# Attention kernel: PSUM pools merged into one ring of two-bank tiles, with a rebuilt prologue, conditioning projection, AV/row-sum stage and pipeline order

A Trainium2 kernel in Tile, reviewed for correctness before it was run.

## The reference

~~~python
import numpy as np
import jax
import jax.numpy as jnp
def _softmax(x, axis=-1):
    return jax.nn.softmax(x, axis=axis)
def _gelu(x):
    return jax.nn.gelu(x, approximate=True)
def _silu(x):
    return jax.nn.silu(x)
def _sigmoid(x):
    return jax.nn.sigmoid(x)
def _layernorm(x, axis=-1, eps=1e-05):
    m = jnp.mean(x, axis=axis, keepdims=True)
    v = jnp.var(x, axis=axis, keepdims=True)
    return (x - m) / jnp.sqrt(v + eps)
def _scatter_add(tgt, idx, src, axis=0):
    return tgt.at[idx].add(src)
def _segment_sum(src, seg, n):
    return jax.ops.segment_sum(src, seg, n)
kernel_name = 'mk_cond_resid_d1_seqx_r2_6301cc'
def setup_inputs(seed: int=0):
    np.random.seed(seed)
    _w = jnp.asarray
    def _rec_inputs():
        import jax
        import jax.numpy as jnp
        _rk = jax.random.key(seed)
        x = -0.0002928 + 1 * jax.random.normal(jax.random.fold_in(_rk, 1), (8, 512, 512), jnp.float32)
        _lenS = 512 - jax.random.randint(jax.random.fold_in(_rk, 7), (8,), 0, max(1, 512 // 4) + 1, jnp.int32)
        _lenS2 = 512 - jax.random.randint(jax.random.fold_in(_rk, 8), (8,), 0, max(1, 512 // 4) + 1, jnp.int32)
        cond_1024 = 0.0061147 + 1.02565 * jax.random.normal(jax.random.fold_in(_rk, 11), (8, 512), jnp.float32)
        return (x, cond_1024)
    x, cond_1024 = _rec_inputs()
    def _L0_cond_setup():
        import jax, jax.numpy as jnp
        import numpy as np
        D_MODEL = 512
        NUM_HEADS = 16
        HEAD_DIM = D_MODEL // NUM_HEADS
        def _split_heads(t):
            B, S, _ = t.shape
            return t.reshape(B, S, NUM_HEADS, HEAD_DIM).transpose(0, 2, 1, 3)
        key = jax.random.key(seed)
        ks = jax.random.split(key, 8)
        B, S = (4, 512)
        scale = 1.0 / np.sqrt(D_MODEL)
        return {'x': jax.random.normal(ks[0], (B, S, D_MODEL), jnp.float32), 'tokens': jax.random.normal(ks[1], (B, 1, D_MODEL), jnp.float32), 'Wq': jax.random.normal(ks[2], (D_MODEL, D_MODEL), jnp.float32) * scale, 'bq': jnp.zeros((D_MODEL,), jnp.float32), 'Wk': jax.random.normal(ks[3], (D_MODEL, D_MODEL), jnp.float32) * scale, 'bk': jnp.zeros((D_MODEL,), jnp.float32), 'Wv': jax.random.normal(ks[4], (D_MODEL, D_MODEL), jnp.float32) * scale, 'bv': jnp.zeros((D_MODEL,), jnp.float32)}
    _L0_cond_all = _L0_cond_setup()
    _L0_cond_in = {k: v for k, v in _L0_cond_all.items() if k in ('Wq', 'bq', 'Wk', 'bk', 'Wv', 'bv')}
    del _L0_cond_all
    return {'x': x, 'cond_1024': cond_1024, 'L0_cond_Wq': _L0_cond_in['Wq'], 'L0_cond_bq': _L0_cond_in['bq'], 'L0_cond_Wk': _L0_cond_in['Wk'], 'L0_cond_bk': _L0_cond_in['bk'], 'L0_cond_Wv': _L0_cond_in['Wv'], 'L0_cond_bv': _L0_cond_in['bv']}
def reference(x, cond_1024, L0_cond_Wq, L0_cond_bq, L0_cond_Wk, L0_cond_bk, L0_cond_Wv, L0_cond_bv):
    import jax
    import jax.numpy as jnp
    def _L0_cond_ref(x, tokens, Wq, bq, Wk, bk, Wv, bv):
        import jax, jax.numpy as jnp
        import numpy as np
        D_MODEL = 512
        NUM_HEADS = 16
        HEAD_DIM = D_MODEL // NUM_HEADS
        def _split_heads(t):
            B, S, _ = t.shape
            return t.reshape(B, S, NUM_HEADS, HEAD_DIM).transpose(0, 2, 1, 3)
        Q = _split_heads(x @ Wq.T + bq)
        K = _split_heads(x @ Wk.T + bk)
        V = _split_heads(x @ Wv.T + bv)
        tQ = _split_heads(tokens @ Wq.T + bq)
        tK = _split_heads(tokens @ Wk.T + bk)
        cQ = Q + tQ
        cK = K + tK
        scores = jnp.einsum('bhqd,bhkd->bhqk', cQ, cK) / jnp.sqrt(jnp.float32(HEAD_DIM))
        attn = jax.nn.softmax(scores, axis=-1)
        out = jnp.einsum('bhqk,bhkd->bhqd', attn, V)
        B, H, S, hd = out.shape
        return out.transpose(0, 2, 1, 3).reshape(B, S, D_MODEL)
    x = x + _L0_cond_ref(x, cond_1024[:, None, :], L0_cond_Wq, L0_cond_bq, L0_cond_Wk, L0_cond_bk, L0_cond_Wv, L0_cond_bv)
    return x
_drawn_inputs = setup_inputs
def setup_inputs(seed=0):
    import zlib
    import numpy as np
    out = dict(_drawn_inputs(seed))
    spreads = {'L0_cond_bq': (0.0, 0.38), 'L0_cond_bk': (0.0, 0.8), 'L0_cond_bv': (0.0, 0.1)}
    factors = {}
    for name, (base, spread) in spreads.items():
        noise = np.random.default_rng([zlib.crc32(name.encode()), seed]).standard_normal(out[name].shape)
        drawn = base * np.exp(spread * noise) if base else spread * noise
        out[name] = jnp.asarray(drawn.astype(out[name].dtype))
    for name, factor in factors.items():
        out[name] = (out[name] * factor).astype(out[name].dtype)
    return out
~~~

## The kernel before

This version passed the check below.

~~~python
import math
from contextlib import ExitStack
import concourse.bass as bass
import concourse.tile as tile
from concourse import mybir
from concourse.masks import make_identity
from concourse._compat import with_exitstack
F32 = mybir.dt.float32
BF16 = mybir.dt.bfloat16
AF = mybir.ActivationFunctionType
ALU = mybir.AluOpType
AX = mybir.AxisListType
@with_exitstack
def kernel_body(
    ctx: ExitStack,
    tc: tile.TileContext,
    x: bass.AP,
    cond: bass.AP,
    Wq: bass.AP,
    bq: bass.AP,
    Wk: bass.AP,
    bk: bass.AP,
    Wv: bass.AP,
    bv: bass.AP,
    out: bass.AP,
):
    nc = tc.nc
    P = 128
    B, S, D = x.shape
    HD = 32
    H = D // HD
    G = D // P
    HG = P // HD
    NP = HG // 2
    NS = S // P
    NC = D // P
    SCALE = 1.0 / math.sqrt(HD)
    T = B * G
    const = ctx.enter_context(tc.tile_pool(name="const", bufs=1))
    stage = ctx.enter_context(tc.tile_pool(name="stage", bufs=2))
    xp = ctx.enter_context(tc.tile_pool(name="xp", bufs=3))
    xtp = ctx.enter_context(tc.tile_pool(name="xtp", bufs=2))
    qkp = ctx.enter_context(tc.tile_pool(name="qkp", bufs=4))
    ep = ctx.enter_context(tc.tile_pool(name="ep", bufs=8))
    accp = ctx.enter_context(tc.tile_pool(name="accp", bufs=4))
    op = ctx.enter_context(tc.tile_pool(name="op", bufs=2))
    ps_s = ctx.enter_context(tc.tile_pool(name="ps_s", bufs=3, space=bass.MemoryType.PSUM))
    ps_mm = ctx.enter_context(tc.tile_pool(name="ps_mm", bufs=1, space=bass.MemoryType.PSUM))
    ps_av = ctx.enter_context(tc.tile_pool(name="ps_av", bufs=1, space=bass.MemoryType.PSUM))
    def bank(name, dt=F32):
        return ps_mm.tile([P, 512], dt, tag="mm", name=name)
    def pair(name):
        return ps_s.tile([P, 2, 512], F32, tag="s", name=name)
    xs = {}
    def load_x(b):
        if b < B:
            xs[b] = xp.tile([P, NS, D], F32, tag="x", name=f"x_{b}")
            xv = x[b].rearrange("(c p) d -> p c d", p=P)
            for c in range(0, NS, 2):
                nc.sync.dma_start(xs[b][:, c : c + 2, :], xv[:, c : c + 2, :])
    ws = {}
    def load_w(n, w):
        ws[n] = stage.tile([P, NC, D], F32, tag="w", name=f"w_{n}")
        wv = w.rearrange("(c p) d -> p c d", p=P)
        for c in range(0, NC, 2):
            nc.scalar.dma_start(ws[n][:, c : c + 2, :], wv[:, c : c + 2, :])
    load_x(0)
    load_w("q", Wq)
    load_w("k", Wk)
    cond_sb = const.tile([B, D], F32, tag="cond", name="cond_sb")
    nc.sync.dma_start(cond_sb, cond)
    bqk = const.tile([P, 2, NC], F32, tag="bqk", name="bqk")
    nc.sync.dma_start(bqk[:, 0, :], bq.rearrange("(c p) -> p c", p=P))
    nc.sync.dma_start(bqk[:, 1, :], bk.rearrange("(c p) -> p c", p=P))
    bv_row = const.tile([1, D], F32, tag="bv_row", name="bv_row")
    nc.sync.dma_start(bv_row, bv.rearrange("(o d) -> o d", o=1))
    load_x(1)
    ident = const.tile([P, P], F32, tag="ident", name="ident")
    make_identity(nc, ident)
    identb = const.tile([P, P], BF16, tag="identb", name="identb")
    nc.vector.tensor_copy(identb, ident)
    ones = const.tile([P, P], F32, tag="ones", name="ones")
    nc.vector.memset(ones, 1.0)
    onesb = const.tile([P, P], BF16, tag="onesb", name="onesb")
    nc.vector.memset(onesb, 1.0)
    split = []
    for i in range(2):
        m = const.tile([P, NS, HG, HD], BF16, tag=f"split{i}", name=f"split{i}")
        nc.vector.memset(m, 0.0)
        split.append(m)
    vs = [const.tile([P, NS, D], F32, tag=f"v{i}", name=f"v{i}") for i in range(2)]
    wT = {}
    def transpose_w(n):
        wT[n] = const.tile([P, NC, D], F32, tag=f"wT{n}", name=f"wT_{n}")
        for c2 in range(0, NC, 2):
            pt = pair(f"pw_{n}_{c2}")
            for i in range(2):
                for dc in range(NC):
                    nc.tensor.transpose(
                        pt[:, i, dc * P : (dc + 1) * P],
                        ws[n][:, dc, (c2 + i) * P : (c2 + i + 1) * P],
                        ident,
                    )
            if c2:
                nc.vector.tensor_copy(wT[n][:, c2 : c2 + 2, :], pt)
            else:
                nc.scalar.copy(wT[n][:, c2 : c2 + 2, :], pt)
    xT = {}
    def transpose_x(n):
        b, sc = divmod(n, NS)
        if b >= B:
            return
        if sc == 0:
            xT[b] = xtp.tile([P, NC, S], F32, tag="xT", name=f"xT_{b}")
        pt = bank(f"px_{n}")
        for cc in range(NC):
            nc.tensor.transpose(
                pt[:, cc * P : (cc + 1) * P], xs[b][:, sc, cc * P : (cc + 1) * P], ident
            )
        nc.scalar.copy(
            xT[b][:, :, sc * P : (sc + 1) * P], pt.rearrange("p (c s) -> p c s", c=NC)
        )
    qkT = {}
    open_bank = {}
    def project_qk(t, n, half):
        if t >= T:
            return
        b, g = divmod(t, G)
        i = "qk".index(n)
        if half == 0:
            open_bank[n] = bank(f"p{n}_{t}")
        pt = open_bank[n]
        for cc in range(2 * half, 2 * half + 2):
            nc.tensor.matmul(
                pt,
                wT[n][:, cc, g * P : (g + 1) * P],
                xT[b][:, cc, :],
                start=(cc == 0),
                stop=(cc == NC - 1),
            )
        if half:
            o = qkp.tile([P, S], F32, tag=n, name=f"{n}T_{t}")
            nc.scalar.activation(o, pt, AF.Identity, bias=tok[:, i * NC + g, b : b + 1])
            qkT[n, t] = o
    def project_v(n, half):
        b, sc = divmod(n, NS)
        if b >= B:
            return
        if half == 0:
            open_bank["v"] = bank(f"pv_{n}")
        pt = open_bank["v"]
        for cc in range(2 * half, 2 * half + 2):
            nc.tensor.matmul(
                pt,
                xT[b][:, cc, sc * P : (sc + 1) * P],
                wT["v"][:, cc, :],
                start=(cc == 0),
                stop=(cc == NC - 1),
            )
        if half:
            nc.vector.tensor_tensor(vs[b % 2][:, sc, :], pt, bvb, ALU.add)
    nmax = {}
    def row_max(t, qc):
        if t >= T:
            return
        if qc == 0:
            nmax[t] = op.tile([P, NS, HG, 1], F32, tag="nmax", name=f"nmax_{t}", bufs=3)
        ps = [pair(f"pm_{t}_{qc}_{pr}") for pr in range(NP)]
        for j in range(HG):
            r = slice(j * HD, (j + 1) * HD)
            nc.tensor.matmul(
                ps[j // 2][:, j % 2, :],
                qkT["q", t][r, qc * P : (qc + 1) * P],
                qkT["k", t][r, :],
                start=True,
                stop=True,
            )
        for pr in range(NP):
            nc.vector.tensor_reduce(
                nmax[t][:, qc, pr * 2 : pr * 2 + 2, 0], ps[pr], AX.X, ALU.max, negate=True
            )
    def split_max(t):
        if t >= T:
            return
        m, sp = nmax.pop(t), split[t % 2]
        rest = op.tile([P, NS, HG, 1], F32, tag="rest", name=f"rest_{t}")
        nc.vector.tensor_copy(sp[:, :, :, 0:1], m)
        nc.vector.tensor_tensor(rest, m, sp[:, :, :, 0:1], ALU.subtract)
        nc.vector.tensor_copy(sp[:, :, :, 1:2], rest)
        nc.vector.tensor_tensor(sp[:, :, :, 2:3], rest, sp[:, :, :, 1:2], ALU.subtract)
    maxT = {}
    def transpose_max(t):
        if t >= T:
            return
        pt = bank(f"pmt_{t}", BF16)
        for qc in range(NS):
            nc.tensor.transpose(
                pt[:, qc * P : (qc + 1) * P],
                split[t % 2][:, qc, :, :].rearrange("p h e -> p (h e)"),
                identb,
            )
        maxT[t] = op.tile([P, S], BF16, tag="maxT", name=f"maxT_{t}")
        nc.scalar.copy(maxT[t], pt)
    es = {}
    acc = {}
    def exponentials(t, kc):
        st = [pair(f"st_{t}_{kc}_{pr}") for pr in range(NP)]
        for j in range(HG):
            r = slice(j * HD, (j + 1) * HD)
            nc.tensor.matmul(
                st[j // 2][:, j % 2, :],
                qkT["k", t][r, kc * P : (kc + 1) * P],
                qkT["q", t][r, :],
                start=True,
                stop=False,
            )
        for j in range(HG):
            r = slice(j * HD, j * HD + 3)
            nc.tensor.matmul(
                st[j // 2][:, j % 2, :], onesb[r, :], maxT[t][r, :], start=False, stop=True
            )
        for pr in range(NP):
            e = ep.tile([P, 2, S], F32, tag="e", name=f"e_{t}_{kc}_{pr}")
            nc.scalar.activation(e, st[pr], AF.Exp, scale=SCALE)
            es[t, kc, pr] = e
            if kc == 1:
                acc[t, pr] = accp.tile([P, 2, S], F32, tag="acc", name=f"acc_{t}_{pr}")
                nc.gpsimd.tensor_tensor(acc[t, pr], es[t, 0, pr], e, ALU.add)
            elif kc > 1:
                nc.gpsimd.tensor_tensor(acc[t, pr], acc[t, pr], e, ALU.add)
    av, oT, sT = {}, {}, {}
    def times_v(t, kc):
        if t < 0:
            return
        b, g = divmod(t, G)
        if kc == 0:
            av[t] = ps_av.tile([P, S], F32, tag="av", name=f"av_{t}")
        for j in range(HG):
            nc.tensor.matmul(
                av[t][j * HD : (j + 1) * HD, :],
                vs[b % 2][:, kc, (g * HG + j) * HD : (g * HG + j + 1) * HD],
                es[t, kc, j // 2][:, j % 2, :],
                start=(kc == 0),
                stop=(kc == NS - 1),
            )
        if kc == NS - 1:
            oT[t] = op.tile([P, S], F32, tag="oT", name=f"oT_{t}")
            nc.vector.tensor_copy(oT[t], av.pop(t))
    def sums(t):
        if t < 0:
            return
        pt = bank(f"psum_{t}")
        for j in range(HG):
            nc.tensor.matmul(
                pt[j * HD : (j + 1) * HD, :],
                ones[:, :HD],
                acc[t, j // 2][:, j % 2, :],
                start=True,
                stop=True,
            )
        sT[t] = op.tile([P, S], F32, tag="sT", name=f"sT_{t}")
        nc.scalar.copy(sT[t], pt)
    def finish(t):
        if t < 0:
            return
        b, g = divmod(t, G)
        pt = pair(f"po_{t}")
        for i, o in enumerate((sT.pop(t), oT.pop(t))):
            for qc in range(NS):
                nc.tensor.transpose(
                    pt[:, i, qc * P : (qc + 1) * P], o[:, qc * P : (qc + 1) * P], ident
                )
        rec = op.tile([P, NS, HG, 1], F32, tag="rec", name=f"rec_{t}")
        pv = pt.rearrange("p i (c h e) -> p i c h e", c=NS, h=HG)
        nc.vector.reciprocal(rec, pv[:, 0, :, :, 0:1])
        res = op.tile([P, NS, P], F32, tag="res", name=f"res_{t}")
        nc.vector.tensor_tensor(
            res.rearrange("p c (h e) -> p c h e", h=HG),
            pv[:, 1],
            rec.broadcast_to([P, NS, HG, HD]),
            ALU.mult,
        )
        y = op.tile([P, NS, P], F32, tag="y", name=f"y_{t}")
        nc.gpsimd.tensor_tensor(y, res, xs[b][:, :, g * P : (g + 1) * P], ALU.add)
        nc.sync.dma_start(
            out[b].rearrange("(c p) d -> p c d", p=P)[:, :, g * P : (g + 1) * P], y
        )
    for n in range(NS):
        transpose_x(n)
    transpose_w("q")
    transpose_w("k")
    load_w("v", Wv)
    pc = bank("pcond")
    for cc in range(NC):
        nc.tensor.transpose(
            pc[:, cc * B : (cc + 1) * B], cond_sb[:, cc * P : (cc + 1) * P], ident[:B, :B]
        )
    condT = const.tile([P, NC, B], F32, tag="condT", name="condT")
    nc.vector.tensor_copy(condT.rearrange("p c b -> p (c b)"), pc[:, : NC * B])
    pt_tok = pair("ptok")
    for i, n in enumerate("qk"):
        for dc in range(NC):
            for cc in range(NC):
                nc.tensor.matmul(
                    pt_tok[:, i, dc * B : (dc + 1) * B],
                    wT[n][:, cc, dc * P : (dc + 1) * P],
                    condT[:, cc, :],
                    start=(cc == 0),
                    stop=(cc == NC - 1),
                )
    b1 = bqk.unsqueeze(3).broadcast_to([P, 2, NC, B])
    tok0 = const.tile([P, 2, NC, B], F32, tag="tok0", name="tok0")
    tok1 = const.tile([P, 2, NC, B], F32, tag="tok", name="tok")
    nc.vector.tensor_tensor(
        tok0, pt_tok[:, :, : NC * B].rearrange("p i (c b) -> p i c b", b=B), b1, ALU.add
    )
    nc.vector.tensor_tensor(tok1, tok0, b1, ALU.add)
    tok = tok1.rearrange("p i c b -> p (i c) b")
    for t in range(2):
        for n in "qk":
            for half in range(2):
                project_qk(t, n, half)
        if t == 0:
            for qc in range(NS):
                row_max(0, qc)
            split_max(0)
    pb = bank("pbv")
    nc.tensor.matmul(pb, ones[0:1, :], bv_row, start=True, stop=True)
    bvb = const.tile([P, D], F32, tag="bvb", name="bvb")
    nc.vector.tensor_copy(bvb, pb)
    transpose_w("v")
    transpose_max(0)
    for n in range(NS):
        for half in range(2):
            project_v(n, half)
    row_max(1, 0)
    for n in range(NS, NS + 2):
        transpose_x(n)
    for t in range(T + 1):
        live = t < T
        if live:
            exponentials(t, 0)
        project_qk(t + 2, "q", 0)
        row_max(t + 1, 1)
        project_qk(t + 2, "q", 1)
        times_v(t - 1, NS - 1)
        sums(t - 1)
        if live:
            exponentials(t, 1)
        project_qk(t + 2, "k", 0)
        row_max(t + 1, 2)
        project_qk(t + 2, "k", 1)
        if live:
            times_v(t, 0)
        finish(t - 1)
        if t % G == 0 and live:
            load_x(t // G + 2)
        if live:
            exponentials(t, 2)
        project_v(t + NS, 0)
        row_max(t + 1, 3)
        split_max(t + 1)
        project_v(t + NS, 1)
        if live:
            times_v(t, 1)
        if live:
            exponentials(t, 3)
            times_v(t, 2)
        transpose_x(t + NS + 2)
        row_max(t + 2, 0)
        transpose_max(t + 1)
_INS = [
    "x", "cond_1024", "L0_cond_Wq", "L0_cond_bq", "L0_cond_Wk", "L0_cond_bk", "L0_cond_Wv",
    "L0_cond_bv",
]
_OUTS = [((8, 512, 512), "float32")]
def kernel(**inputs):
    import numpy as _np
    import concourse.bacc as _bacc
    import concourse.tile as _tile
    from concourse import mybir as _mybir
    from concourse.bass_utils import run_bass_kernel_spmd as _run
    nc = _bacc.Bacc("TRN2", target_bir_lowering=False, num_devices=1)
    arrays, args = {}, []
    for name in _INS:
        a = _np.ascontiguousarray(inputs[name])
        arrays[f"in_{name}_dram"] = a
        args.append(nc.dram_tensor(f"in_{name}_dram", a.shape, _mybir.dt.from_np(a.dtype), kind="ExternalInput").ap())
    for i, (shape, dtype) in enumerate(_OUTS):
        dt = _mybir.dt.from_np(_np.dtype(dtype))
        args.append(nc.dram_tensor(f"out_{i}_dram", shape, dt, kind="ExternalOutput").ap())
    with _tile.TileContext(nc) as tc:
        kernel_body(tc, *args)
    r = _run(nc, [arrays], core_ids=[0])
    got = tuple(r.results[0][f"out_{i}_dram"] for i in range(len(_OUTS)))
    return got[0]
~~~

## The change

The three PSUM pools become one ring of four two-bank tiles, so any stage can use any free pair of banks. The AV product and the row sums of a head group share one pair and leave in a single copy. The conditioning projection uses wide matmuls in four column tiles, followed by transposes and one reduction. AV work moves a full trip behind the exponentials, and the last group sums its exponentials on TensorE, which shortens the start and the tail.

~~~diff
--- before.py
+++ after.py
@@ -40,18 +40,14 @@
     stage = ctx.enter_context(tc.tile_pool(name="stage", bufs=2))
     xp = ctx.enter_context(tc.tile_pool(name="xp", bufs=3))
     xtp = ctx.enter_context(tc.tile_pool(name="xtp", bufs=2))
     qkp = ctx.enter_context(tc.tile_pool(name="qkp", bufs=4))
-    ep = ctx.enter_context(tc.tile_pool(name="ep", bufs=8))
-    accp = ctx.enter_context(tc.tile_pool(name="accp", bufs=4))
+    ep = ctx.enter_context(tc.tile_pool(name="ep", bufs=13))
+    accp = ctx.enter_context(tc.tile_pool(name="accp", bufs=3))
     op = ctx.enter_context(tc.tile_pool(name="op", bufs=2))
-    ps_s = ctx.enter_context(tc.tile_pool(name="ps_s", bufs=3, space=bass.MemoryType.PSUM))
-    ps_mm = ctx.enter_context(tc.tile_pool(name="ps_mm", bufs=1, space=bass.MemoryType.PSUM))
-    ps_av = ctx.enter_context(tc.tile_pool(name="ps_av", bufs=1, space=bass.MemoryType.PSUM))
-    def bank(name, dt=F32):
-        return ps_mm.tile([P, 512], dt, tag="mm", name=name)
+    ring = ctx.enter_context(tc.tile_pool(name="ring", bufs=4, space=bass.MemoryType.PSUM))
     def pair(name):
-        return ps_s.tile([P, 2, 512], F32, tag="s", name=name)
+        return ring.tile([P, 2, 512], F32, tag="s", name=name)
     xs = {}
     def load_x(b):
         if b < B:
             xs[b] = xp.tile([P, NS, D], F32, tag="x", name=f"x_{b}")
@@ -63,13 +59,13 @@
         ws[n] = stage.tile([P, NC, D], F32, tag="w", name=f"w_{n}")
         wv = w.rearrange("(c p) d -> p c d", p=P)
         for c in range(0, NC, 2):
             nc.scalar.dma_start(ws[n][:, c : c + 2, :], wv[:, c : c + 2, :])
+    cond_sb = const.tile([B, D], F32, tag="cond", name="cond_sb")
+    nc.sync.dma_start(cond_sb, cond)
     load_x(0)
     load_w("q", Wq)
     load_w("k", Wk)
-    cond_sb = const.tile([B, D], F32, tag="cond", name="cond_sb")
-    nc.sync.dma_start(cond_sb, cond)
     bqk = const.tile([P, 2, NC], F32, tag="bqk", name="bqk")
     nc.sync.dma_start(bqk[:, 0, :], bq.rearrange("(c p) -> p c", p=P))
     nc.sync.dma_start(bqk[:, 1, :], bk.rearrange("(c p) -> p c", p=P))
     bv_row = const.tile([1, D], F32, tag="bv_row", name="bv_row")
@@ -87,8 +83,10 @@
     for i in range(2):
         m = const.tile([P, NS, HG, HD], BF16, tag=f"split{i}", name=f"split{i}")
         nc.vector.memset(m, 0.0)
         split.append(m)
+    condT = const.tile([P, NC, HD], F32, tag="condT", name="condT")
+    nc.vector.memset(condT, 0.0)
     vs = [const.tile([P, NS, D], F32, tag=f"v{i}", name=f"v{i}") for i in range(2)]
     wT = {}
     def transpose_w(n):
         wT[n] = const.tile([P, NC, D], F32, tag=f"wT{n}", name=f"wT_{n}")
@@ -105,61 +103,51 @@
                 nc.vector.tensor_copy(wT[n][:, c2 : c2 + 2, :], pt)
             else:
                 nc.scalar.copy(wT[n][:, c2 : c2 + 2, :], pt)
     xT = {}
-    def transpose_x(n):
+    def transpose_x(n, pt):
         b, sc = divmod(n, NS)
         if b >= B:
             return
         if sc == 0:
             xT[b] = xtp.tile([P, NC, S], F32, tag="xT", name=f"xT_{b}")
-        pt = bank(f"px_{n}")
         for cc in range(NC):
             nc.tensor.transpose(
                 pt[:, cc * P : (cc + 1) * P], xs[b][:, sc, cc * P : (cc + 1) * P], ident
             )
         nc.scalar.copy(
             xT[b][:, :, sc * P : (sc + 1) * P], pt.rearrange("p (c s) -> p c s", c=NC)
         )
     qkT = {}
-    open_bank = {}
-    def project_qk(t, n, half):
+    def project_qk(t, n, pt):
         if t >= T:
             return
         b, g = divmod(t, G)
         i = "qk".index(n)
-        if half == 0:
-            open_bank[n] = bank(f"p{n}_{t}")
-        pt = open_bank[n]
-        for cc in range(2 * half, 2 * half + 2):
+        for cc in range(NC):
             nc.tensor.matmul(
                 pt,
                 wT[n][:, cc, g * P : (g + 1) * P],
                 xT[b][:, cc, :],
                 start=(cc == 0),
                 stop=(cc == NC - 1),
             )
-        if half:
-            o = qkp.tile([P, S], F32, tag=n, name=f"{n}T_{t}")
-            nc.scalar.activation(o, pt, AF.Identity, bias=tok[:, i * NC + g, b : b + 1])
-            qkT[n, t] = o
-    def project_v(n, half):
+        o = qkp.tile([P, S], F32, tag=n, name=f"{n}T_{t}")
+        nc.scalar.activation(o, pt, AF.Identity, bias=tok[:, i, g, b : b + 1])
+        qkT[n, t] = o
+    def project_v(n, pt):
         b, sc = divmod(n, NS)
         if b >= B:
             return
-        if half == 0:
-            open_bank["v"] = bank(f"pv_{n}")
-        pt = open_bank["v"]
-        for cc in range(2 * half, 2 * half + 2):
+        for cc in range(NC):
             nc.tensor.matmul(
                 pt,
                 xT[b][:, cc, sc * P : (sc + 1) * P],
                 wT["v"][:, cc, :],
                 start=(cc == 0),
                 stop=(cc == NC - 1),
             )
-        if half:
-            nc.vector.tensor_tensor(vs[b % 2][:, sc, :], pt, bvb, ALU.add)
+        nc.vector.tensor_tensor(vs[b % 2][:, sc, :], pt, bvb, ALU.add)
     nmax = {}
     def row_max(t, qc):
         if t >= T:
             return
@@ -191,17 +179,17 @@
     maxT = {}
     def transpose_max(t):
         if t >= T:
             return
-        pt = bank(f"pmt_{t}", BF16)
+        pt = ring.tile([P, 2, 1024], BF16, tag="s", name=f"pmt_{t}")
         for qc in range(NS):
             nc.tensor.transpose(
-                pt[:, qc * P : (qc + 1) * P],
+                pt[:, 0, qc * P : (qc + 1) * P],
                 split[t % 2][:, qc, :, :].rearrange("p h e -> p (h e)"),
                 identb,
             )
         maxT[t] = op.tile([P, S], BF16, tag="maxT", name=f"maxT_{t}")
-        nc.scalar.copy(maxT[t], pt)
+        nc.scalar.copy(maxT[t], pt[:, 0, :S])
     es = {}
     acc = {}
     def exponentials(t, kc):
         st = [pair(f"st_{t}_{kc}_{pr}") for pr in range(NP)]
@@ -222,154 +210,177 @@
         for pr in range(NP):
             e = ep.tile([P, 2, S], F32, tag="e", name=f"e_{t}_{kc}_{pr}")
             nc.scalar.activation(e, st[pr], AF.Exp, scale=SCALE)
             es[t, kc, pr] = e
+            if t == T - 1:
+                continue
             if kc == 1:
                 acc[t, pr] = accp.tile([P, 2, S], F32, tag="acc", name=f"acc_{t}_{pr}")
                 nc.gpsimd.tensor_tensor(acc[t, pr], es[t, 0, pr], e, ALU.add)
             elif kc > 1:
                 nc.gpsimd.tensor_tensor(acc[t, pr], acc[t, pr], e, ALU.add)
-    av, oT, sT = {}, {}, {}
-    def times_v(t, kc):
-        if t < 0:
-            return
+    def times_v(t, kc, pt):
         b, g = divmod(t, G)
-        if kc == 0:
-            av[t] = ps_av.tile([P, S], F32, tag="av", name=f"av_{t}")
         for j in range(HG):
             nc.tensor.matmul(
-                av[t][j * HD : (j + 1) * HD, :],
+                pt[j * HD : (j + 1) * HD, :],
                 vs[b % 2][:, kc, (g * HG + j) * HD : (g * HG + j + 1) * HD],
                 es[t, kc, j // 2][:, j % 2, :],
                 start=(kc == 0),
                 stop=(kc == NS - 1),
             )
-        if kc == NS - 1:
-            oT[t] = op.tile([P, S], F32, tag="oT", name=f"oT_{t}")
-            nc.vector.tensor_copy(oT[t], av.pop(t))
-    def sums(t):
-        if t < 0:
-            return
-        pt = bank(f"psum_{t}")
+    def times_ones(of, pt, start, stop):
         for j in range(HG):
             nc.tensor.matmul(
                 pt[j * HD : (j + 1) * HD, :],
                 ones[:, :HD],
-                acc[t, j // 2][:, j % 2, :],
-                start=True,
-                stop=True,
-            )
-        sT[t] = op.tile([P, S], F32, tag="sT", name=f"sT_{t}")
-        nc.scalar.copy(sT[t], pt)
+                of[j // 2][:, j % 2, :],
+                start=start,
+                stop=stop,
+            )
+    oT = {}
+    def leave(t, pt):
+        oT[t] = op.tile([P, 2, S], F32, tag="oT", name=f"oT_{t}")
+        nc.vector.tensor_copy(oT[t], pt)
+    def weighted(t):
+        if t < 0:
+            return
+        pt = pair(f"av_{t}")
+        for kc in range(NS):
+            times_v(t, kc, pt[:, 0, :])
+        times_ones([acc[t, pr] for pr in range(NP)], pt[:, 1, :], True, True)
+        leave(t, pt)
     def finish(t):
         if t < 0:
             return
         b, g = divmod(t, G)
         pt = pair(f"po_{t}")
-        for i, o in enumerate((sT.pop(t), oT.pop(t))):
+        o = oT.pop(t)
+        for i in (1, 0):
             for qc in range(NS):
                 nc.tensor.transpose(
-                    pt[:, i, qc * P : (qc + 1) * P], o[:, qc * P : (qc + 1) * P], ident
+                    pt[:, i, qc * P : (qc + 1) * P], o[:, i, qc * P : (qc + 1) * P], ident
                 )
         rec = op.tile([P, NS, HG, 1], F32, tag="rec", name=f"rec_{t}")
         pv = pt.rearrange("p i (c h e) -> p i c h e", c=NS, h=HG)
-        nc.vector.reciprocal(rec, pv[:, 0, :, :, 0:1])
+        nc.vector.reciprocal(rec, pv[:, 1, :, :, 0:1])
         res = op.tile([P, NS, P], F32, tag="res", name=f"res_{t}")
         nc.vector.tensor_tensor(
             res.rearrange("p c (h e) -> p c h e", h=HG),
-            pv[:, 1],
+            pv[:, 0],
             rec.broadcast_to([P, NS, HG, HD]),
             ALU.mult,
         )
         y = op.tile([P, NS, P], F32, tag="y", name=f"y_{t}")
-        nc.gpsimd.tensor_tensor(y, res, xs[b][:, :, g * P : (g + 1) * P], ALU.add)
+        last = nc.vector if t == T - 1 else nc.gpsimd
+        last.tensor_tensor(y, res, xs[b][:, :, g * P : (g + 1) * P], ALU.add)
         nc.sync.dma_start(
             out[b].rearrange("(c p) d -> p c d", p=P)[:, :, g * P : (g + 1) * P], y
         )
-    for n in range(NS):
-        transpose_x(n)
-    transpose_w("q")
-    transpose_w("k")
-    load_w("v", Wv)
-    pc = bank("pcond")
+    tok = const.tile([P, 2, NC, B], F32, tag="tok", name="tok")
+    def condition(i):
+        n = "qk"[i]
+        pt = pair(f"ptok_{n}")
+        for cc in range(NC):
+            nc.tensor.matmul(
+                pt[cc * HD : (cc + 1) * HD, 0, :], condT[:, cc, :], wT[n][:, cc, :]
+            )
+        part = const.tile([P, D], F32, tag=f"part{n}", name=f"part_{n}")
+        nc.vector.tensor_copy(part, pt[:, 0, :])
+        for dc in range(NC):
+            nc.tensor.transpose(
+                pt[:, 1, dc * P : (dc + 1) * P], part[:, dc * P : (dc + 1) * P], ident
+            )
+        sum4 = const.tile([P, NC, B], F32, tag=f"sum4{n}", name=f"sum4_{n}")
+        nc.vector.tensor_reduce(
+            sum4,
+            pt[:, 1, :].rearrange("p (d c e) -> p d e c", d=NC, c=NC)[:, :, 0:B, :],
+            AX.X,
+            ALU.add,
+        )
+        b1 = bqk[:, i, :].unsqueeze(2).broadcast_to([P, NC, B])
+        nc.vector.tensor_tensor(sum4, sum4, b1, ALU.add)
+        nc.vector.tensor_tensor(tok[:, i], sum4, b1, ALU.add)
+    def both(one, two):
+        pt = pair(f"both_{id(one)}")
+        one(pt[:, 0, :])
+        two(pt[:, 1, :])
+    pc = pair("pcond")
     for cc in range(NC):
         nc.tensor.transpose(
-            pc[:, cc * B : (cc + 1) * B], cond_sb[:, cc * P : (cc + 1) * P], ident[:B, :B]
-        )
-    condT = const.tile([P, NC, B], F32, tag="condT", name="condT")
-    nc.vector.tensor_copy(condT.rearrange("p c b -> p (c b)"), pc[:, : NC * B])
-    pt_tok = pair("ptok")
-    for i, n in enumerate("qk"):
-        for dc in range(NC):
-            for cc in range(NC):
-                nc.tensor.matmul(
-                    pt_tok[:, i, dc * B : (dc + 1) * B],
-                    wT[n][:, cc, dc * P : (dc + 1) * P],
-                    condT[:, cc, :],
-                    start=(cc == 0),
-                    stop=(cc == NC - 1),
-                )
-    b1 = bqk.unsqueeze(3).broadcast_to([P, 2, NC, B])
-    tok0 = const.tile([P, 2, NC, B], F32, tag="tok0", name="tok0")
-    tok1 = const.tile([P, 2, NC, B], F32, tag="tok", name="tok")
-    nc.vector.tensor_tensor(
-        tok0, pt_tok[:, :, : NC * B].rearrange("p i (c b) -> p i c b", b=B), b1, ALU.add
+            pc[:, 0, cc * B : (cc + 1) * B], cond_sb[:, cc * P : (cc + 1) * P], ident[:B, :B]
+        )
+    nc.vector.tensor_copy(
+        condT[:, :, 0:B], pc[:, 0, : NC * B].rearrange("p (c b) -> p c b", b=B)
     )
-    nc.vector.tensor_tensor(tok1, tok0, b1, ALU.add)
-    tok = tok1.rearrange("p i c b -> p (i c) b")
-    for t in range(2):
-        for n in "qk":
-            for half in range(2):
-                project_qk(t, n, half)
-        if t == 0:
-            for qc in range(NS):
-                row_max(0, qc)
-            split_max(0)
-    pb = bank("pbv")
-    nc.tensor.matmul(pb, ones[0:1, :], bv_row, start=True, stop=True)
+    for n in range(0, NS, 2):
+        px = pair(f"px_{n}")
+        transpose_x(n, px[:, 0, :])
+        transpose_x(n + 1, px[:, 1, :])
+    transpose_w("q")
+    condition(0)
+    pq = pair("pqk_0")
+    project_qk(0, "q", pq[:, 0, :])
+    transpose_w("k")
+    condition(1)
+    project_qk(0, "k", pq[:, 1, :])
+    load_w("v", Wv)
+    pq = pair("pqk_1")
+    project_qk(1, "q", pq[:, 0, :])
+    row_max(0, 0)
+    project_qk(1, "k", pq[:, 1, :])
+    row_max(0, 1)
+    pb = pair("pbv")
+    nc.tensor.matmul(pb[:, 0, :], ones[0:1, :], bv_row, start=True, stop=True)
     bvb = const.tile([P, D], F32, tag="bvb", name="bvb")
-    nc.vector.tensor_copy(bvb, pb)
+    nc.vector.tensor_copy(bvb, pb[:, 0, :])
     transpose_w("v")
+    row_max(0, 2)
+    pv0 = pair("pv_0")
+    project_v(0, pv0[:, 0, :])
+    row_max(0, 3)
+    split_max(0)
+    project_v(1, pv0[:, 1, :])
     transpose_max(0)
-    for n in range(NS):
-        for half in range(2):
-            project_v(n, half)
+    pv0 = pair("pv_2")
+    project_v(2, pv0[:, 0, :])
     row_max(1, 0)
-    for n in range(NS, NS + 2):
-        transpose_x(n)
-    for t in range(T + 1):
-        live = t < T
-        if live:
-            exponentials(t, 0)
-        project_qk(t + 2, "q", 0)
+    px = pair("px_4")
+    transpose_x(NS, px[:, 0, :])
+    transpose_x(NS + 1, px[:, 1, :])
+    for t in range(T):
+        exponentials(t, 0)
         row_max(t + 1, 1)
-        project_qk(t + 2, "q", 1)
-        times_v(t - 1, NS - 1)
-        sums(t - 1)
-        if live:
-            exponentials(t, 1)
-        project_qk(t + 2, "k", 0)
+        if t + 2 < T:
+            pt = pair(f"pq_{t}")
+            project_qk(t + 2, "q", pt[:, 0, :])
+            transpose_x(t + NS + 2, pt[:, 1, :])
+        exponentials(t, 1)
         row_max(t + 1, 2)
-        project_qk(t + 2, "k", 1)
-        if live:
-            times_v(t, 0)
-        finish(t - 1)
-        if t % G == 0 and live:
-            load_x(t // G + 2)
-        if live:
-            exponentials(t, 2)
-        project_v(t + NS, 0)
+        weighted(t - 1)
+        exponentials(t, 2)
         row_max(t + 1, 3)
         split_max(t + 1)
-        project_v(t + NS, 1)
-        if live:
-            times_v(t, 1)
-        if live:
-            exponentials(t, 3)
-            times_v(t, 2)
-        transpose_x(t + NS + 2)
+        if t + 2 < T:
+            pt = pair(f"pk_{t}")
+            project_qk(t + 2, "k", pt[:, 0, :])
+        finish(t - 1)
+        if t % G == 0:
+            load_x(t // G + 2)
+        exponentials(t, 3)
         row_max(t + 2, 0)
+        if t + 3 < T:
+            pt = pair(f"pv_{t}")
+            project_v(t + 3, pt[:, 0, :])
         transpose_max(t + 1)
+    pt = pair(f"av_{T - 1}")
+    for kc in range(NS):
+        times_v(T - 1, kc, pt[:, 0, :])
+        times_ones(
+            [es[T - 1, kc, pr] for pr in range(NP)], pt[:, 1, :], kc == 0, kc == NS - 1
+        )
+    leave(T - 1, pt)
+    finish(T - 1)
 _INS = [
     "x", "cond_1024", "L0_cond_Wq", "L0_cond_bq", "L0_cond_Wk", "L0_cond_bk", "L0_cond_Wv",
     "L0_cond_bv",
 ]
~~~

## The check

The check is the build for the chip, then a run in the instruction-level simulator with its race detector on. The run must end, and the outputs must be finite and agree with the reference within bounds. The ways it can end:

A. it passes
B. a data race: two accesses to the same memory (SBUF, PSUM or DRAM) that nothing orders, a PSUM bank conflict among them
C. a semaphore race: a wait that different increments can meet, or an increment or clear that is not ordered with a wait and can change what the wait sees
D. deadlock or hang: instructions wait on each other for ever, whether the build finds the cycle, the simulator stops, or the run times out
E. NaN or inf turns up in an output or on the way
F. wrong values: finite, but they differ from the reference by more than the check allows
G. a read of memory that was never written or still holds another tile's data, or an access out of bounds
H. the build refuses the kernel: no space, an operand or instruction that the hardware rules do not allow, or a check of the builder such as low-precision accumulation
I. the chip stops the program with an error

## The review, before the run

**PSUM capacity.** The ring holds 4 tiles of 4096 B per partition, exactly eight banks. The BF16 `[P, 2, 1024]` tile has the same size, and each 512-column output stays in one bank.

**Ring order.** The prologue holds at most three pairs at once: `pqk_1` or `pv_0` across a `row_max` that takes two. In the loop every pair is drained by ScalarE or VectorE work that needs no later pair. No cycle found.

**`e` slots.** `weighted(t - 1)` follows `exponentials(t, 1)`, so 8 + 4 = 12 tiles are live. `e(t,2,0)` takes slot 13, and `e(t,2,1)` waits for `weighted(t - 1)`, whose PE work and ring tile come earlier. Safe.

**`acc` slots.** Two old and two new sums want three slots. The first write of `acc[t, 1]` waits for a slot until `times_ones` of t-1 has read its operands. Those need only the kc=3 adds of t-1, which are earlier in GpSimd order. A wait, not a cycle.

**Trip counts.**
- `project_v` covers 0..2 before the loop and 3..31 inside it. Chunk 4b+3 is made in trip 4b, and `weighted(4b)` reads it in trip 4b+1.
- `vs[b % 2]` is overwritten from trip 4b+5, after `weighted(4b+3)` in trip 4b+4.
- `transpose_x` has reached chunk t+5 before `project_qk(t + 2)` needs it. `xT[b+2]` starts in trip 4b+2, after the last reader of `xT[b]`.
- `load_x` reuses the oldest x slot after the matching `finish`.

**Conditioning.** `condT` is zeroed, then its first B columns of each chunk are filled. Four 32-row outputs cover all 128 partitions, so `part` is fully written. The view `"p (d c e) -> p d e c"` reduced over c gives `cond @ W.T` per (d, b), and the bias is added twice as the reference requires. The matmul omits `start`/`stop`; defaults are presumably a complete group, a small risk.

**AV and sums.** These use separate banks. Each head owns a quadrant, so its `start` clears only its own written bits. For T-1, `kc == 0` and `kc == NS - 1` bracket the sum and no `acc` is read. `finish` swaps indices consistently: sums in 1, values in 0.

**SBUF space, the least trusted place.** Bytes per partition, all pools open together:
- const: cond 2048, bqk 32, bv_row 2048, identities and ones 1536, split 2048, condT 512, v 16384, wT 24576, bvb 2048, tok 256, `part` 2×2048, `sum4` 2×128. Total 55840. The short tiles `[B, D]` and `[1, D]` still reserve their bytes on every partition.
- stage 16384, xp 24576, xtp 16384, qkp 16384.
- ep 13×4096 = 53248, accp 3×4096 = 12288.
- op: nmax 192, rest 128, maxT 2048, oT 8192, rec 128, res 4096, y 4096. Total 18880.

The sum is 213984 B. The Trainium skill's SBUF page gives 224 KiB active on trn2 less 16 KiB of DMA-descriptor scratch, about 208 KiB or 212992 B. The request is 992 B too large.

The old version summed to 193120 B and fitted easily. The new buffers in `ep` and `accp` alone would give 209504 B, which also fits. The extra 4480 B of constants, mostly the two `part_{n}` tiles, carries it over. Nothing closes a pool early or lets tags share space. Only a limit about 1 KiB looser than documented would save it.

**Numerics.** The max split and exponent scaling are unchanged, and fp32 accumulation is kept.

Chances: A 28%, B 1%, C 1%, D 4%, E 1%, F 2%, G 1%, H 61%, I 1%.

Forecast: H

## The result

The version was refused by the build.

~~~text
ValueError: Not enough space for pool "op" with 18.4375 kb per partition, max_allocated=0 in MemoryType.SB. There was 17.3125 kb per partition left
  Pool allocated at kernel.py:46
  line 404, in kernel: kernel_body(tc, *args)
~~~

## The repair

A later version passed the same check. Against the failing version:

~~~diff
--- before.py
+++ after.py
@@ -270,11 +270,10 @@
             rec.broadcast_to([P, NS, HG, HD]),
             ALU.mult,
         )
-        y = op.tile([P, NS, P], F32, tag="y", name=f"y_{t}")
         last = nc.vector if t == T - 1 else nc.gpsimd
-        last.tensor_tensor(y, res, xs[b][:, :, g * P : (g + 1) * P], ALU.add)
+        last.tensor_tensor(res, res, xs[b][:, :, g * P : (g + 1) * P], ALU.add)
         nc.sync.dma_start(
-            out[b].rearrange("(c p) d -> p c d", p=P)[:, :, g * P : (g + 1) * P], y
+            out[b].rearrange("(c p) d -> p c d", p=P)[:, :, g * P : (g + 1) * P], res
         )
     tok = const.tile([P, 2, NC, B], F32, tag="tok", name="tok")
     def condition(i):
~~~

## Why

**The fault.** The SBUF pools together ask for more bytes per partition than the builder has. The message reports no illegal instruction and no wrong ordering.

**What grew.**
- `ep` went from `bufs=8` to `bufs=13` at 4096 B each, which adds 20480 B.
- `accp` went from `bufs=4` to `bufs=3` at 4096 B each, which gives back 4096 B.
- `const` gained two `part` tiles `[P, D]` in F32 (4096 B) and two `sum4` tiles (256 B). `condT` widened from B to HD columns (384 B more), and `tok0` was dropped (256 B less). The net is 4480 B.

The old request was 193120 B, so the new one is 193120 + 16384 + 4480 = 213984 B.

**How the message arises.** `op` is the last SBUF pool opened, so it is the one refused, although its own size did not change. The old `oT` and `sT` tags (2 × 2048 B each) became one `oT` tag of 2 × 4096 B.

Its tags are nmax 192, rest 128, maxT 2048, oT 8192, rec 128, res 4096 and y 4096, which sum to 18880 B. That is exactly the message's `18.4375 kb`.

The pools opened before it sum to 195104 B:
- const 55840
- stage 16384
- xp 24576
- xtp 16384
- qkp 16384
- ep 53248
- accp 12288

The message gives `17.3125 kb per partition left`, which is 17728 B, so `op` is short by 1152 B. The growth in `ep` and `accp` alone would have totalled 209504 B. By the limit the message implies, 195104 + 17728 = 212832 B, that would have fitted. The added constants carried it over.

**The repair.** It deletes the tile `y = op.tile([P, NS, P], F32, tag="y", name=f"y_{t}")`, so two slots of 2048 B go. `op` becomes 14784 B, or 14.4375 KiB, which fits in 17728 B with 2944 B spare. The cure is real: the space is no longer requested.

The other two edited lines follow from that deletion. `last.tensor_tensor(res, res, ...)` adds the residual in place, element for element over one shape, and the output DMA now reads `res`. Tile orders the multiply into `res`, the add and the DMA by their accesses to the same tile. The two `res` slots are now held until the output DMA has read them, as the `y` slots were before. Every line of the repair belongs to this fault.

The repair leaves the PSUM ring, the 13 `ep` slots, the three `acc` slots and the new pipeline order untouched. Since the repaired version passed, none of these fails the check in that version.

**Not settled.** The implied limit is 160 B below the documented 208 KiB (212992 B). Nothing shown says what takes those 160 B. Other savings, such as `ep` with `bufs=12` (4096 B less), would also fit by the same arithmetic, but were not run.

## On a chip

The build refused the kernel, so nothing reached a chip. The Trainium skill's SBUF page gives trn2 224 KiB per partition less a 16 KiB descriptor scratch, and the 213984 B requested would not fit beside that scratch. What such an overlap would do to this kernel is not shown; the DMAs its text issues go out from sync and scalar, not from GpSimd, whose descriptor rings the scratch holds.

## The review in hindsight

The review was right, and the step that decided it was adding up every pool instead of looking only at the changed ones: "The sum is 213984 B." Its figure of 18880 B for `op` matches the tool's 18.4375 kb exactly. It also saw that the changes to `ep` and `accp` alone would still have fitted and that the added constants, mostly the `part_{n}` tiles, tipped the balance.

One small inexactness remains. It measured against the documented 212992 B and predicted an excess of "992 B". The message implies 212832 B and an excess of 1152 B. The difference of 160 B worked in the forecast's favour and could not be read from the code. Its ring, slot and trip-count arguments named no other fault, and the repaired version, which keeps that structure, passed.

## What to carry to other kernels

When a change raises `bufs` or adds constant tiles, sum all SBUF pools again, slot count times largest tile for every tag, and compare with about 208 KiB per partition on trn2. Leave a margin, because the limit implied here was 160 B below that figure. The pool named in the error is the one that did not fit; it need not be the one that grew. A tile that only holds an elementwise result on its way to an output DMA can often be dropped by writing, element for element, over an input of the same shape that nothing else reads later, which freed 4096 B here.
